# A change to a kernel

A Trainium2 kernel in Tile for eight cores. Each change is traced through the code before it is run; then its result is given, and at the end why.

## The inputs

From the reference program:

~~~python
kernel_name = 'mk_xattn_ffn_d1_seqx_r8_af38a8'
~~~

The reference program's inputs, by name, type and shape, before any split over the cores:

~~~text
x: bfloat16 [16, 256, 128]
ctx_1024: bfloat16 [16, 1601, 128]
L0_xattn_q_w: bfloat16 [128, 128]
L0_xattn_q_b: bfloat16 [128]
L0_xattn_k_w: bfloat16 [128, 128]
L0_xattn_k_b: bfloat16 [128]
L0_xattn_v_w: bfloat16 [128, 128]
L0_xattn_v_b: bfloat16 [128]
L0_xattn_o_w: bfloat16 [128, 128]
L0_xattn_o_b: bfloat16 [128]
L0_ffn_router_w: bfloat16 [8, 128]
L0_ffn_w1: bfloat16 [8, 128, 512]
L0_ffn_w2: bfloat16 [8, 512, 128]
~~~

## The kernel

This version passes the check below. Lines that stand in the diff are not repeated here, as marked.

~~~python
import ml_dtypes
import numpy as np
from concourse import bass, mybir
from concourse.libnrt import CoreAddress, get_dma_mask_from_physical, logical_to_physical_core_id
F32 = mybir.dt.float32
BF = mybir.dt.bfloat16
I32 = mybir.dt.int32
AF = mybir.ActivationFunctionType
ALU = mybir.AluOpType
AX = mybir.AxisListType
ET = mybir.EngineType
NEG = -30000.0
SCALE = 8.0 ** -0.5
CAP = 1281.0
SAFE = 160.0
BIG = 3.0e38
def input_shard_spec():
    ax = ("core_a", "core_b", "hbm")
    return {"x": (ax, None, None), "ctx_1024": (ax, None, None)}
def _pack(cols):
    off, parts, n = {}, [], 0
    for k, a in cols.items():
        off[k] = (n, a.shape[1])
        n += a.shape[1]
        parts.append(a)
    return np.concatenate(parts, 1).astype(ml_dtypes.bfloat16), off
def _consts():
    p = np.arange(128)
    A, B = {}, {}
    pos = np.arange(256, dtype=np.float32)
    freq = 1.0 / 10000.0 ** (np.arange(4, dtype=np.float32) / 4)
    ang = pos[None, :] * freq[(p % 4)][:, None]
    sign = np.where(p % 8 < 4, -1.0, 1.0)[:, None]
    A["cos"] = np.cos(ang)
    A["sin"] = np.sin(ang) * sign
    A["hm"] = np.repeat((np.arange(4)[None, :] == ((p // 8) % 4)[:, None]).astype(float), 64, axis=1)
    A["hb"] = (np.arange(16)[None, :] == (p // 8)[:, None]).astype(float)
    m = np.zeros((128, 2, 2, 128))
    j = np.arange(128)
    for v in range(2):
        for hf in range(2):
            i = (32 * hf + p % 32)[:, None]
            ok = ((j < 64) & (j >= i) & (v == 0)) | ((j >= 64) & (j - 64 <= i))
            m[:, v, hf] = np.where(ok, 0.0, NEG)
    B["mask"] = m.reshape(128, 512)
    B["irep"] = (np.arange(32)[None, :] == (p % 32)[:, None]).astype(float)
    B["triu"] = (p[:, None] < p[None, :]).astype(float)
    B["ones"] = np.ones((128, 128))
    e = np.zeros((4, 32))
    for hh in range(4):
        e[hh, 8 * hh : 8 * hh + 8] = 1.0
    B["eo"] = np.broadcast_to(e.reshape(1, 128), (128, 128))
    mq = np.zeros((128, 2, 128))
    i = (p % 64)[:, None]
    for v in range(2):
        ok = ((j < 64) & (j >= i) & (v == 0)) | ((j >= 64) & (j - 64 <= i))
        mq[:, v] = np.where(ok, 0.0, NEG)
    B["mq"] = mq.reshape(128, 256)
    return _pack(A), _pack(B)
def kernel(tc, ins, outs):
    nc = tc.nc
    x, ctx = ins["x"], ins["ctx_1024"]
    out = outs[0]
    (caA, offA), (caB, offB) = _consts()
    tabA = nc.inline_tensor(caA, name="tabA")
    tabB = nc.inline_tensor(caB, name="tabB")
    rmask = np.zeros((8, 64), np.float32)
    for r in range(8):
        for q in range(8):
            rmask[r, q * 8 : q * 8 + 8] = 1.0 if q < r else 0.0
    rtab = nc.inline_tensor(rmask, name="rtab")
# ... lines 72 to 98 stand in the diff
        nc.scalar.dma_start(out=wn[:, 0, :], in_=ins["L0_xattn_q_w"][:, :])
        nc.sync.dma_start(out=cA[:], in_=tabA[:, :])
        nc.sync.dma_start(out=wn[:, 2, :], in_=ins["L0_xattn_v_w"][:, :])
# ... lines 102 to 146 stand in the diff
        xn = sb.tile([128, 4, 128], BF, name="xn")
        st = sb.tile([128, 4, 6], F32, name="st")
        mv = sb.tile([128, 4, 2], F32, name="mv")
        rs = sb.tile([128, 4], F32, name="rs")
        qr = sb.tile([128, 2, 256], BF, name="qr")
        qx = sb.tile([128, 2, 4, 4, 64], BF, name="qx")
        sq = sb.tile([128, 2, 2, 256], BF, name="sq")
        ra = sb.tile([128, 2, 2, 2, 256], BF, name="ra")
# ... lines 155 to 233 stand in the diff
            cp(
                vx[:, b].rearrange("k t g x -> k (t g) x").rearrange("k a (h x) -> k a h x", x=40)[:, :, :, 0:8],
                pv[:].rearrange("k t g h d -> k (t g) h d"),
            )
        maskv = C("mask").rearrange("p (v f k) -> p v f k", v=2, f=2)
# ... lines 239 to 287 stand in the diff
                            start=True,
                            stop=True,
                        )
# ... lines 291 to 310 stand in the diff
                flag[0:1, b : b + 1], engines=[ET.PE, ET.DVE, ET.Pool], min_val=0, max_val=128
            )[1]
            with tc.If(rv < 128, preferred_fallthrough_block=False):
                true_max(b)
# ... lines 315 to 353 stand in the diff
        st2 = sb.tile([128, 4, 6], F32, name="st2")
# ... lines 355 to 363 stand in the diff
        M = sb.tile([128, 4, 8], BF, name="M")
        sh = sb.tile([128, 4], F32, name="sh")
# ... lines 366 to 637 stand in the diff
        finv = fin[:].rearrange("p i d -> p (i d)")
        def region(piece, t, r):
            if piece == "b0":
                return (t[:, r, 0], finv[:, 0:256])
            if piece == "b1j0":
                return (t[:, r, 1, 0:128], finv[:, 256:384])
            return (t[:, r, 1, 128:256], finv[:, 384:512])
        with tc.collective(replica_groups=groups, shared_outs=[alls[:]], sems=4) as cc:
            for stage in ((0,), (1,), (2, 3)):
                for arm in tc.SwitchCoreId([ET.Pool], n=128):
                    lg0 = arm.logical - arm.logical % 8
                    rank = arm.logical % 8
                    t_phys = logical_to_physical_core_id(lg0)
                    if rank == 0:
                        if stage[0] == 0:
                            cc.wait_entry_barrier(synchronizes=[])
                        for k in stage:
                            piece, rr = pieces[k]
                            tot = 0
                            for r in range(rr.start, rr.stop):
                                m = get_dma_mask_from_physical(logical_to_physical_core_id(lg0 + r), t_phys)
                                tot += bin(m).count("1")
                            cc.wait_inc(cc.sems[k], tot, acquire=[region(piece, alls, rr)[0]])
                    else:
                        t = CoreAddress.from_physical(t_phys)
                        for k in stage:
                            piece, rr = pieces[k]
                            if rr.start <= rank < rr.stop:
                                dst, src = region(piece, alls, rank)
                                cc.remote_dma(
                                    dst,
                                    src,
                                    remote_sem=cc.sems[k],
                                    pid=t.pnc,
                                    routing_id=t.rid,
                                    dma_engine_mask=get_dma_mask_from_physical(arm.pa.phys, t_phys),
                                )
        ov = out.rearrange("(r b) (p j) d -> b p r (j d)", b=2, j=2)
        nc.sync.dma_start(out=ov[0, :, 1:8], in_=alls[:, 1:8, 0])
        for b in range(2):
            nc.scalar.dma_start(
                out=out[b].rearrange("(p j) d -> p j d", j=2), in_=fin[:, 2 * b : 2 * b + 2, :]
            )
        nc.sync.dma_start(out=ov[1, :, 1:4], in_=alls[:, 1:4, 1])
        nc.sync.dma_start(out=ov[1, :, 4:8], in_=alls[:, 4:8, 1])
~~~

## The check

Each version is built for the chip and then run in the instruction-level simulator with its race detector on. The run must end, and the outputs must be finite and agree with the reference within bounds. A version can fail by a data race, a semaphore race, a deadlock, NaN or inf, wrong values, a read of memory that it has not written, or a refusal by the build. The simulator fills memory that was never written with NaN and refuses most reads of bytes that still belong to an earlier tile. Tile gives a tile its slot at its first write; tiles of one tag take their slots in the order in which the code first writes them, while other ready work may be reordered; a deadlock over slots is found when the kernel is built. The race detector takes semaphore waits and drains, with what follows from them, as order. Queue order serves between TensorE's matmuls and transposes, except in the row-tile case below; on another engine it does not order a compute instruction's write after an earlier compute instruction's read, whatever the distance. It also counts as data races, when nothing orders them, two engines on one PSUM bank and 32-partition quadrant, reads included; two matmuls from different row tiles of one tiling mode into one bank and quadrant; and two Pool instructions in which different Q7 cores both read or both write the same 16 partitions, the cores being counted from each operand's start partition. A wait on an engine's compute instruction covers its earlier compute instructions. Most reads of SBUF or PSUM bytes last written under another tensor's name are refused, padding included.

## Change 1, to the kernel above

~~~diff
--- before.py
+++ after.py
@@ -72,27 +72,32 @@
     groups = [list(range(8))]
     with (
         tc.sbuf_pool(name="sb", bufs=1) as sb,
-        tc.psum_pool(name="pbig", bufs=3) as pbig,
+        tc.psum_pool(name="pbig", bufs=1) as pbig,
         tc.psum_pool(name="psm", bufs=2) as psm,
+        tc.manual_schedule(engines={ET.PE, ET.Activation, ET.DVE, ET.Pool}),
     ):
+        V, P_, T = nc.vector, nc.gpsimd, nc.tensor
         nc.scalar.preload_act_table_set("natural_log_exp_and_others")
         xt = sb.tile([128, 2, 2, 128], BF, name="xt")
         ct = sb.tile([128, 2, 2, 128], BF, name="ct")
         cA = sb.tile([128, caA.shape[1]], BF, name="cA")
         cB = sb.tile([128, caB.shape[1]], BF, name="cB")
         wn = sb.tile([128, 4, 128], BF, name="wn")
-        bcol = sb.tile([128, 4], BF, name="bcol")
-        obr = sb.tile([1, 128], BF, name="obr")
         rwn = sb.tile([8, 128], BF, name="rwn")
         w1 = sb.tile([128, 8, 512], BF, name="w1")
         w2 = sb.tile([128, 8, 4, 128], BF, name="w2")
         rm = sb.tile([1, 8, 8], F32, name="rm")
+        brow = sb.tile([1, 4, 2, 128], BF, name="brow")
         def C(k):
             if k in offA:
                 a, n = offA[k]
                 return cA[:, a : a + n]
             a, n = offB[k]
             return cB[:, a : a + n]
+        def big(tag, shape, name):
+            return pbig.tile(shape, F32, name=name, tag=tag)
+        def sm(shape, name, dt=F32):
+            return psm.tile(shape, dt, name=name, tag="sm")
         nc.sync.dma_start(out=xt[:], in_=x.rearrange("b (p j) d -> p b j d", j=2))
         nc.scalar.dma_start(out=ct[:], in_=ctx[:, 0:256, :].rearrange("b (p j) d -> p b j d", j=2))
         nc.sync.dma_start(out=wn[:, 1, :], in_=ins["L0_xattn_k_w"][:, :])
@@ -102,45 +107,60 @@
         nc.sync.dma_start(out=cB[:], in_=tabB[:, :])
         nc.sync.dma_start(out=wn[:, 3, :], in_=ins["L0_xattn_o_w"][:, :])
         w1d, w2d = ins["L0_ffn_w1"], ins["L0_ffn_w2"]
-        pid = nc.sync.partition_id()
-        nc.sync.dma_start(out=rm[:].rearrange("o a b -> o (a b)"), in_=rtab[bass.ds(pid, 1), :])
         for q in range(2):
             nc.sync.dma_start(out=w1[:, 4 * q : 4 * q + 4, :], in_=w1d[4 * q : 4 * q + 4].rearrange("e h f -> h e f"))
         for q in range(2):
             nc.sync.dma_start(
                 out=w2[:, 4 * q : 4 * q + 4], in_=w2d[4 * q : 4 * q + 4].rearrange("e (p c) h -> p e c h", c=4)
             )
-        ident = sb.tile([128, 128], BF, name="ident")[:]
+        pid = nc.sync.partition_id()
+        nc.sync.dma_start(out=rm[:].rearrange("o a b -> o (a b)"), in_=rtab[bass.ds(pid, 1), :])
+        idp = sb.tile([128, 256], BF, name="idp")
+        ident = idp[:, 0:128]
+        wz = sb.tile([128, 512], BF, name="wz")
         vx = sb.tile([128, 2, 4, 4, 160], BF, name="vx")
         ctxT = sb.tile([128, 2, 320], BF, name="ctxT")
         kT = sb.tile([128, 2, 320], BF, name="kT")
         epsc = sb.tile([128, 1], F32, name="epsc")
         alls = sb.tile([128, 8, 2, 256], BF, name="alls")
-        mhalf = sb.tile([128, 2], F32, name="mhalf")
         lgp = sb.tile([128, 4, 16], F32, name="lgp")
         rep = sb.tile([128, 4, 8], F32, name="rep")
         onef = sb.tile([1, 128], F32, name="onef")
-        vbb = sb.tile([128, 128], BF, name="vbb")
-        brow = sb.tile([1, 2, 2, 128], BF, name="brow")
         onr = sb.tile([1, 256], BF, name="onr")
-        for i, k in ((1, "k"), (0, "q")):
-            nc.gpsimd.dma_start(out=brow[:, i, 0, :], in_=ins[f"L0_xattn_{k}_b"].rearrange("(o d) -> o d", o=1))
-        def bias_load(i):
-            k = "kqvo"[i]
-            nc.gpsimd.dma_start(out=bcol[:, i : i + 1], in_=ins[f"L0_xattn_{k}_b"].rearrange("(p o) -> p o", o=1))
-        nc.gpsimd.memset(ident, 0.0)
-        nc.gpsimd.affine_select(
+        mhalf = sb.tile([128, 2], F32, name="mhalf")
+        ebase = sb.tile([128, 2, 128], F32, name="ebase")
+        U32 = mybir.dt.uint32
+        V.memset(wz[:].bitcast(U32), 0)
+        V.memset(idp[:].bitcast(U32), 0)
+        def row_load(k, i):
+            P_.dma_start(out=brow[:, i, 0, :], in_=ins[f"L0_xattn_{k}_b"].rearrange("(o d) -> o d", o=1))
+        row_load("k", 1)
+        row_load("q", 0)
+        P_.affine_select(
             out=ident, in_=ident, compare_op=ALU.not_equal, fill=1.0, base=0, pattern=[[-1, 128]], channel_multiplier=1
         )
-        bias_load(2)
-        bias_load(3)
-        nc.gpsimd.dma_start(out=obr[:], in_=ins["L0_xattn_o_b"].rearrange("(o d) -> o d", o=1))
-        nc.gpsimd.dma_start(out=rwn[:], in_=ins["L0_ffn_router_w"][:, :])
-        nc.vector.memset(onr[:], 1.0)
-        nc.vector.memset(ctxT[:, :, 0:64], 0.0)
-        nc.vector.memset(kT[:, :, 0:64], 0.0)
-        nc.vector.memset(epsc[:], 1e-5)
-        nc.vector.memset(vx[:, 0].rearrange("p b c d -> p (b c d)").bitcast(mybir.dt.uint32), 0)
+        P_.affine_select(
+            out=idp[:, 128:256].rearrange("p (a h e) -> p a h e", h=2, e=4),
+            in_=idp[:, 128:256].rearrange("p (a h e) -> p a h e", h=2, e=4),
+            compare_op=ALU.not_equal,
+            fill=1.0,
+            base=-4,
+            pattern=[[-8, 16], [4, 2], [-1, 4]],
+            channel_multiplier=1,
+        )
+        row_load("v", 2)
+        row_load("o", 3)
+        P_.dma_start(out=rwn[:], in_=ins["L0_ffn_router_w"][:, :])
+        P_.memset(ebase[:], float(np.exp(SCALE)))
+        V.memset(epsc[:], 1e-5)
+        V.memset(onr[:], 1.0)
+        V.memset(ctxT[:, :, 0:64], 0.0)
+        V.memset(kT[:, :, 0:64], 0.0)
+        V.memset(vx[:, 0].rearrange("p b c d -> p (b c d)").bitcast(U32), 0)
+        V.memset(lgp[:], BIG)
+        V.memset(rep[:], BIG)
+        V.memset(onef[:], 1.0)
+        V.memset(mhalf[:], -0.5)
         wT = sb.tile([128, 2, 256], BF, name="wT")
         wvo = sb.tile([128, 2, 128], BF, name="wvo")
         xnT = sb.tile([128, 2, 256], BF, name="xnT")
@@ -155,79 +175,104 @@
         ke = sb.tile([128, 2, 256], BF, name="ke")
         hmv = C("hm").rearrange("p (h q) -> p h q", h=4)
         csv = cA[:, 0:512].rearrange("p (v s) -> p v s", v=2)
-        def ctx_T(b):
-            pc = psm.tile([128, 2, 128], BF, name=f"pc{b}", tag="sm")
+        wps = big("C", [128, 2, 512], "wps")
+        def warm(dst, n=1):
+            for _ in range(n):
+                T.matmul(dst, wz[:, 0:128], wz[:], start=True, stop=True, skip_group_check=True)
+        def tiles(b):
+            return (2 * b, 2 * b + 1)
+        def bsl(b):
+            return slice(2 * b, 2 * b + 2)
+        def ctx_T(b, cp):
+            pc = sm([128, 2, 128], f"pc{b}", BF)
             for j in range(2):
-                nc.tensor.transpose(pc[:, j, :], ct[:, b, j, :], ident)
-            nc.scalar.copy(ctxT[:, b, 64:320].rearrange("d (p j) -> d j p", j=2), pc[:])
-        def ln1_stats(b):
-            for i in (2 * b, 2 * b + 1):
-                nc.vector.bn_stats(st[:, i, :], xt[:, b, i % 2, :])
-            for i in (2 * b, 2 * b + 1):
-                nc.vector.bn_aggr(mv[:, i, :], st[:, i, :])
+                T.transpose(pc[:, j, :], ct[:, b, j, :], ident)
+            cp(ctxT[:, b, 64:320].rearrange("d (p j) -> d j p", j=2), pc[:])
+        def ln1_bn(b):
+            for i in tiles(b):
+                V.bn_stats(st[:, i, :], xt[:, b, i % 2, :])
+        def ln1_aggr(b):
+            for i in tiles(b):
+                V.bn_aggr(mv[:, i, :], st[:, i, :])
         def ln1_rs(b):
-            bs = slice(2 * b, 2 * b + 2)
-            nc.scalar.activation(rs[:, bs], mv[:, bs, 1], AF.Ln, bias=epsc[:], scale=1.0)
-            nc.scalar.activation(rs[:, bs], rs[:, bs], AF.Exp, scale=-0.5)
+            nc.scalar.activation(rs[:, bsl(b)], mv[:, bsl(b), 1], AF.Ln, bias=epsc[:], scale=1.0)
+            nc.scalar.activation(rs[:, bsl(b)], rs[:, bsl(b)], AF.Exp, scale=-0.5)
         def ln1_apply(b, eng):
-            for i in (2 * b, 2 * b + 1):
+            for i in tiles(b):
                 eng.tensor_scalar(
                     xn[:, i, :], xt[:, b, i % 2, :], mv[:, i, 0:1], rs[:, i : i + 1], ALU.subtract, ALU.mult
                 )
-        def x_T(b):
-            px = psm.tile([128, 2, 128], BF, name=f"px{b}", tag="sm")
+        def x_T(b, cp):
+            px = sm([128, 2, 128], f"px{b}", BF)
             for j in range(2):
-                nc.tensor.transpose(px[:, j, :], xn[:, 2 * b + j, :], ident)
-            nc.scalar.copy(xnT[:, b, :].rearrange("d (p j) -> d j p", j=2), px[:])
-        def bias_mm(pq, i):
-            for v in range(2):
-                nc.tensor.matmul(
-                    pq[:, v, :], brow[:, i, v, :], onr[:], start=(v == 0), stop=False, skip_group_check=True
-                )
+                T.transpose(px[:, j, :], xn[:, 2 * b + j, :], ident)
+            cp(xnT[:, b, :].rearrange("d (p j) -> d j p", j=2), px[:])
         def proj(pq, i, rhs):
             for v in range(2):
-                nc.tensor.matmul(
-                    pq[:, v, :], wT[:, i, 128 * v : 128 * v + 128], rhs, start=False, stop=True, skip_group_check=True
+                T.matmul(
+                    pq[:, v, :],
+                    wT[:, i, 128 * v : 128 * v + 128],
+                    rhs,
+                    start=(v == 0),
+                    stop=False,
+                    skip_group_check=True,
                 )
+            for v in range(2):
+                T.matmul(pq[:, v, :], brow[:, i, v, :], onr[:], start=False, stop=True, skip_group_check=True)
         def rope(eng, src, i, b, dst, cs):
             eng.tensor_tensor(ra[:, i, b, :, cs], src[:, :, cs], csv[:, :, cs], ALU.mult)
             eng.tensor_tensor(dst, ra[:, i, b, 0, cs], ra[:, i, b, 1, cs], ALU.add)
         def expand_q(b, t0, t1):
             n = t1 - t0
             src = qr[:, b, 64 * t0 : 64 * t1].rearrange("p (t q) -> p t q", q=64)
-            nc.vector.tensor_tensor(
+            V.tensor_tensor(
                 qx[:, b, t0:t1],
                 src.unsqueeze(2).to_broadcast([128, n, 4, 64]),
                 hmv.unsqueeze(1).to_broadcast([128, n, 4, 64]),
                 ALU.mult,
             )
         flag = sb.tile([1, 2], I32, name="flag")
-        def check_mm(b):
-            pn = psm.tile([128, 512], F32, name=f"pn{b}", tag="sm")
+        pns, oks = {}, {}
+        def squares(b):
+            V.tensor_tensor(sq[:, 0, b], kT[:, b, 64:320], kT[:, b, 64:320], ALU.mult)
+            V.tensor_tensor(sq[:, 1, b], qr[:, b], qr[:, b], ALU.mult)
+        def check_a(b):
+            pn = pns[b] = sm([128, 512], f"pn{b}")
             for i in range(2):
                 for j in range(2):
-                    nc.tensor.matmul(
+                    T.matmul(
                         pn[:, 16 * (2 * i + j) : 16 * (2 * i + j) + 16],
                         sq[:, i, b, 128 * j : 128 * j + 128],
                         C("hb"),
                         start=True,
                         stop=True,
                     )
+        def check_b(b):
             mx = sb.tile([128, 1], F32, name=f"mx{b}")
-            ok = sb.tile([128, 1], BF, name=f"ok{b}")
-            nc.vector.tensor_reduce(mx[:], pn[:, 0:64], axis=AX.X, op=ALU.max)
-            nc.vector.tensor_scalar(ok[:], mx[:], SAFE, None, ALU.is_le)
-            nc.tensor.matmul(pn[0:1, 256:257], ok[:], C("ones")[:, 0:1], start=True, stop=True)
-            nc.vector.tensor_copy(flag[:, b : b + 1], pn[0:1, 256:257])
+            ok = oks[b] = sb.tile([128, 1], BF, name=f"ok{b}")
+            V.tensor_reduce(mx[:], pns[b][:, 0:64], axis=AX.X, op=ALU.max)
+            V.tensor_scalar(ok[:], mx[:], SAFE, None, ALU.is_le)
+        def check_c(b):
+            T.matmul(pns[b][0:1, 256:257], oks[b][:], C("ones")[:, 0:1], start=True, stop=True)
+            V.tensor_copy(flag[:, b : b + 1], pns[b][0:1, 256:257])
         def v_mm(b):
-            pv = psm.tile([128, 4, 4, 4, 8], F32, name=f"pv{b}", tag="sm")
+            pv = sm([128, 4, 4, 4, 8], f"pv{b}")
+            T.matmul(
+                pv[:].rearrange("k t g h d -> k t (g h d)"),
+                onr[:, 0:128],
+                brow[:, 2, 0, :].unsqueeze(1).to_broadcast([1, 4, 128]),
+                start=True,
+                stop=False,
+                skip_group_check=True,
+            )
             for t in range(4):
-                nc.tensor.matmul(
+                T.matmul(
                     pv[:, t].rearrange("k g h d -> k (g h d)"),
                     ctxT[:, b, 64 * t : 64 * t + 128],
                     wvo[:, 0, :],
-                    start=True,
+                    start=False,
                     stop=True,
+                    skip_group_check=True,
                 )
             return pv
         def v_evac(b, pv, cp):
@@ -239,49 +284,52 @@
         mqv = C("mq").rearrange("p (v k) -> p v k", v=2)
         irep, eo = C("irep"), C("eo")
         Pt, Sd = {}, {}
-        def scores(b, tp):
-            S = [pbig.tile([128, 2, 2, 4, 64], F32, name=f"S{b}{tp}{gp}", tag="big") for gp in range(2)]
-            for ti in range(2):
-                t = 2 * tp + ti
-                for g in range(4):
-                    r = slice(32 * g, 32 * g + 32)
-                    nc.tensor.matmul(
-                        S[g // 2][:, g % 2, ti],
-                        kT[r, b, 64 * t : 64 * t + 128],
-                        qx[r, b, t],
-                        start=(ti == 0),
-                        stop=False,
-                        skip_group_check=True,
-                    )
+        def mask_mm(b, tp, gp):
+            S = Sd[b, tp, gp] = big("AB"[gp], [128, 2, 2, 4, 64], f"S{b}{tp}{gp}")
             for ti in range(2):
                 for half in range(2):
                     v = 1 if (tp == 0 and ti == 0) else 0
-                    for g in range(4):
-                        r = slice(32 * g, 32 * g + 32)
-                        nc.tensor.matmul(
-                            S[g // 2][:, g % 2, ti, :, 32 * half : 32 * half + 32],
+                    for gi in range(2):
+                        r = slice(32 * (2 * gp + gi), 32 * (2 * gp + gi) + 32)
+                        T.matmul(
+                            S[:, gi, ti, :, 32 * half : 32 * half + 32],
                             maskv[r, v, half, :],
                             irep[r, :].unsqueeze(1).to_broadcast([32, 4, 32]),
-                            start=False,
-                            stop=(half == 1 and ti == 1),
+                            start=(half == 0 and ti == 0),
+                            stop=False,
                             skip_group_check=True,
                         )
-            Sd[b, tp] = S
-        def exps(b, tp):
-            S = Sd[b, tp]
-            for gp in range(2):
-                P = sb.tile([128, 2, 2, 4, 64], BF, name=f"P{b}{tp}{gp}")
-                Pt[b, tp, gp] = P
-                nc.scalar.activation(P[:], S[gp][:], AF.Exp, scale=SCALE)
-        ebase = sb.tile([128, 2, 128], F32, name="ebase")
+        def kq_mm(b, tp, gp):
+            S = Sd[b, tp, gp]
+            for ti in range(2):
+                t = 2 * tp + ti
+                for gi in range(2):
+                    r = slice(32 * (2 * gp + gi), 32 * (2 * gp + gi) + 32)
+                    T.matmul(
+                        S[:, gi, ti],
+                        kT[r, b, 64 * t : 64 * t + 128],
+                        qx[r, b, t],
+                        start=False,
+                        stop=(ti == 1),
+                        skip_group_check=True,
+                    )
+        def exps(b, tp, gp):
+            P = Pt[b, tp, gp] = sb.tile([128, 2, 2, 4, 64], BF, name=f"P{b}{tp}{gp}")
+            nc.scalar.activation(P[:], Sd[b, tp, gp][:], AF.Exp, scale=SCALE)
+        def scores(b, tp, gp):
+            mask_mm(b, tp, gp)
+            kq_mm(b, tp, gp)
+            exps(b, tp, gp)
         def true_max(b):
+            QR = sm([128, 4, 128], "QR")
+            Q = QR[:, 0:2, :]
+            R = QR[:, 2:3, :].rearrange("p a c -> p (a c)").bitcast(BF).rearrange("p (a c) -> p a c", a=2)
             for t in range(4):
                 v = 1 if t == 0 else 0
                 for g in range(4):
                     r = slice(32 * g, 32 * g + 32)
-                    Q = psm.tile([128, 2, 128], F32, name="Q", tag="sm")
                     for hp in range(2):
-                        nc.tensor.matmul(
+                        T.matmul(
                             Q[:, hp, :],
                             qx[r, b, t, 2 * hp : 2 * hp + 2, :].rearrange("p h q -> p (h q)"),
                             kT[r, b, 64 * t : 64 * t + 128],
@@ -291,20 +339,15 @@
                     m = sb.tile([128, 2], F32, name="fm", tag="fm", bufs=2)
                     D = sb.tile([128, 2, 128], F32, name="fd", tag="fd", bufs=2)
                     E = sb.tile([128, 2, 128], BF, name="fe", tag="fe", bufs=2)
-                    nc.vector.tensor_tensor(
-                        D[:], Q[:], mqv[:, v, :].unsqueeze(1).to_broadcast([128, 2, 128]), ALU.add
-                    )
-                    nc.vector.tensor_reduce(m[:], D[:], axis=AX.X, op=ALU.max)
-                    nc.vector.tensor_tensor(
-                        D[:], D[:], m[:].unsqueeze(2).to_broadcast([128, 2, 128]), ALU.subtract
-                    )
-                    nc.gpsimd.tensor_tensor(E[:], ebase[:], D[:], ALU.pow)
-                    R = psm.tile([128, 2, 128], BF, name="R", tag="sm")
+                    V.tensor_tensor(D[:], Q, mqv[:, v, :].unsqueeze(1).to_broadcast([128, 2, 128]), ALU.add)
+                    V.tensor_reduce(m[:], D[:], axis=AX.X, op=ALU.max)
+                    V.tensor_tensor(D[:], D[:], m[:].unsqueeze(2).to_broadcast([128, 2, 128]), ALU.subtract)
+                    P_.tensor_tensor(E[:], ebase[:], D[:], ALU.pow)
                     for hp in range(2):
-                        nc.tensor.transpose(R[:, hp, :], E[:, hp, :], ident)
-                    nc.vector.tensor_copy(
+                        T.transpose(R[:, hp, :], E[:, hp, :], ident)
+                    V.tensor_copy(
                         Pt[b, t // 2, g // 2][:, g % 2, t % 2].rearrange("k h q -> k (h q)"),
-                        R[:].rearrange("k a c -> k (a c)"),
+                        R.rearrange("k a c -> k (a c)"),
                     )
         def guard(b):
             (rv,) = nc.values_load_multi_w_load_instructions(
@@ -315,39 +358,36 @@
         cn = sb.tile([128, 2, 256], BF, name="cn")
         cds = {}
         def pv_den(b, tp):
-            if tp == 0:
-                cds[b] = psm.tile([128, 2, 256], F32, name=f"cd{b}", tag="sm")
-            cd = cds[b]
+            cd = cds["t"][:, b].rearrange("p (v s) -> p v s", v=2)
+            for hh in range(4):
+                for g in range(4):
+                    T.matmul(
+                        cd[32 * g : 32 * g + 32, 1, 128 * tp : 128 * tp + 128],
+                        eo[:, 32 * hh : 32 * hh + 32],
+                        Pt[b, tp, g // 2][:, g % 2, :, hh, :],
+                        start=(tp == 0 and hh == 0),
+                        stop=False,
+                        skip_group_check=True,
+                    )
             for hh in range(4):
                 for ti in range(2):
                     t = 2 * tp + ti
                     for g in range(4):
-                        nc.tensor.matmul(
+                        T.matmul(
                             cd[32 * g : 32 * g + 32, 0, 64 * t : 64 * t + 64],
                             vx[:, b, t, g, 32 * hh : 32 * hh + 32],
                             Pt[b, tp, g // 2][:, g % 2, ti, hh, :],
-                            start=(tp == 0 and ti == 0 and hh == 0),
-                            stop=False,
+                            start=False,
+                            stop=(tp == 1 and hh == 3 and ti == 1),
                             skip_group_check=True,
                         )
-            for hh in range(4):
-                for g in range(4):
-                    nc.tensor.matmul(
-                        cd[32 * g : 32 * g + 32, 1, 128 * tp : 128 * tp + 128],
-                        eo[:, 32 * hh : 32 * hh + 32],
-                        Pt[b, tp, g // 2][:, g % 2, :, hh, :],
-                        start=False,
-                        stop=(tp == 1 and hh == 3),
-                        skip_group_check=True,
-                    )
         def norm(b, tp):
-            cd = cds[b]
+            cd = cds["t"][:, b].rearrange("p (v s) -> p v s", v=2)
             ts = slice(128 * tp, 128 * tp + 128)
             rd = sb.tile([128, 128], F32, name=f"rd{b}{tp}")
-            nc.vector.reciprocal(rd[:], cd[:, 1, ts])
-            nc.vector.tensor_tensor(cn[:, b, ts], cd[:, 0, ts], rd[:], ALU.mult)
+            V.reciprocal(rd[:], cd[:, 1, ts])
+            V.tensor_tensor(cn[:, b, ts], cd[:, 0, ts], rd[:], ALU.mult)
         x1 = sb.tile([128, 4, 128], F32, name="x1")
-        hf = sb.tile([128, 4, 128], F32, name="hf")
         hb = sb.tile([128, 4, 128], BF, name="hb")
         hT = sb.tile([128, 2, 256], BF, name="hT")
         acc = sb.tile([128, 4, 128], F32, name="acc")
@@ -355,9 +395,10 @@
         mv2 = sb.tile([128, 4, 2], F32, name="mv2")
         ve = sb.tile([128, 4], F32, name="ve")
         rs2 = sb.tile([128, 4], F32, name="rs2")
-        xb = sb.tile([128, 4, 128], F32, name="xb")
-        obc = sb.tile([128, 1], F32, name="obc")
+        r1 = sb.tile([128, 4], F32, name="r1")
+        m1 = sb.tile([128, 4], F32, name="m1")
         x1T = sb.tile([128, 2, 256], F32, name="x1T")
+        rwT = sb.tile([128, 8], BF, name="rwT")
         rcT = sb.tile([128, 8], F32, name="rcT")
         m8 = sb.tile([128, 4, 8], F32, name="m8")
         mr = sb.tile([128, 4, 16], F32, name="mr")
@@ -366,272 +407,258 @@
         Gp = sb.tile([128, 4, 8], F32, name="Gp")
         def cnj(b):
             return cn[:, b, :].rearrange("d (p j) -> d j p", j=2)
-        def tiles(b):
-            return (2 * b, 2 * b + 1)
-        def bsl(b):
-            return slice(2 * b, 2 * b + 2)
-        def x1T_mm(b):
-            pt = psm.tile([128, 2, 128], F32, name=f"pt{b}", tag="sm")
-            nc.tensor.matmul(pt[:], wvo[:, 1, :], cnj(b), start=True, stop=False, skip_group_check=True)
+        def router_rows():
+            prw = sm([128, 8], "prw")
+            T.matmul(prw[:], rwn[:], ident[0:8, 0:8], start=True, stop=False, skip_group_check=True)
+            V.tensor_scalar(rwT[:], prw[:], -1.0 / 128, None, ALU.mult)
+            T.matmul(prw[:], C("ones"), rwT[:], start=False, stop=True, skip_group_check=True)
+            V.tensor_copy(rcT[:], prw[:])
+        pops = {}
+        def x1_pre(b):
+            pp = pops[b] = sm([128, 2, 2, 128], f"po{b}")
+            kw = dict(stop=False, skip_group_check=True)
+            T.matmul(pp[:, 0], ident, xt[:, b], start=True, **kw)
+            T.matmul(
+                pp[:, 0], onr[:, 0:128], brow[:, 3, 0, :].unsqueeze(1).to_broadcast([1, 2, 128]), start=False, **kw
+            )
+            T.matmul(pp[:, 1], brow[:, 3, 0, :], onr[:], start=False, **kw)
             for j in range(2):
-                nc.tensor.matmul(pt[:, j, :], xt[:, b, j, :], ident, start=False, stop=True, skip_group_check=True)
-            nc.vector.tensor_scalar(x1T[:, b, :], pt[:].rearrange("d j p -> d (j p)"), obc[:], None, ALU.add)
+                T.matmul(pp[:, 1, j], xt[:, b, j, :], ident, start=False, **kw)
+        def x1_mm(b):
+            pp = pops[b]
+            kw = dict(start=False, stop=True, skip_group_check=True)
+            for j in range(2):
+                T.matmul(pp[:, 0, j], cnj(b)[:, j, :], wvo[:, 1, :], **kw)
+            T.matmul(pp[:, 1], wvo[:, 1, :], cnj(b), **kw)
+        def x1_evac(b):
+            V.tensor_copy(x1[:, bsl(b)], pops[b][:, 0])
+        def x1T_evac(b, cp):
+            cp(x1T[:, b, :].rearrange("d (j p) -> d j p", j=2), pops[b][:, 1])
         def logit_mm(b):
-            pl = psm.tile([128, 2, 8], F32, name=f"pl{b}", tag="sm")
+            pl = sm([128, 2, 8], f"pl{b}")
             for j in range(2):
-                nc.tensor.matmul(pl[:, j, :], x1T[:, b, 128 * j : 128 * j + 128], rcT[:], start=True, stop=True)
+                T.matmul(pl[:, j, :], x1T[:, b, 128 * j : 128 * j + 128], rcT[:], start=True, stop=True)
             return pl
-        def top_a(b, pl):
-            nc.vector.tensor_copy(lgp[:, bsl(b), 0:8], pl[:])
-            for i in tiles(b):
-                nc.vector.max(m8[:, i, :], lgp[:, i, 0:8])
-        def top_b(b):
-            nc.vector.tensor_copy(rep[:, bsl(b), 0:2], m8[:, bsl(b), 0:2])
-            for i in tiles(b):
-                nc.vector.match_replace(
+        def top_cp(b, pl):
+            V.tensor_copy(lgp[:, bsl(b), 0:8], pl[:])
+        def top(b):
+            for i in tiles(b):
+                V.max(m8[:, i, :], lgp[:, i, 0:8])
+            V.tensor_copy(rep[:, bsl(b), 0:2], m8[:, bsl(b), 0:2])
+            for i in tiles(b):
+                V.match_replace(
                     out=mr[:, i, :], in_to_replace=rep[:, i, :], in_values=lgp[:, i, :], imm_value=-BIG
                 )
-            nc.vector.tensor_scalar(M[:, bsl(b)], mr[:, bsl(b), 0:8], -BIG, 0.5, ALU.is_equal, ALU.mult)
-        def x1_mm(b):
-            po = psm.tile([128, 2, 128], F32, name=f"po{b}", tag="sm")
-            for j in range(2):
-                nc.tensor.matmul(po[:, j, :], cnj(b)[:, j, :], wvo[:, 1, :], start=True, stop=True)
-            nc.vector.tensor_tensor(x1[:, bsl(b)], po[:], xb[:, bsl(b)], ALU.add)
+            V.tensor_scalar(M[:, bsl(b)], mr[:, bsl(b), 0:8], -BIG, 0.5, ALU.is_equal, ALU.mult)
         def ln2_stats(b):
             for i in tiles(b):
-                nc.vector.bn_stats(st2[:, i, :], x1[:, i, :])
-            for i in tiles(b):
-                nc.vector.bn_aggr(mv2[:, i, :], st2[:, i, :])
+                V.bn_stats(st2[:, i, :], pops[b][:, 0, i % 2])
+            for i in tiles(b):
+                V.bn_aggr(mv2[:, i, :], st2[:, i, :])
         def ln2_rs(b):
-            nc.gpsimd.tensor_scalar(ve[:, bsl(b)], mv2[:, bsl(b), 1], 1e-5, None, ALU.add)
-            nc.gpsimd.tensor_tensor(rs2[:, bsl(b)], ve[:, bsl(b)], mhalf[:], ALU.pow)
+            P_.tensor_scalar(ve[:, bsl(b)], mv2[:, bsl(b), 1], 1e-5, None, ALU.add)
+            P_.tensor_tensor(rs2[:, bsl(b)], ve[:, bsl(b)], mhalf[:], ALU.pow)
         def ln2_apply(b):
             for i in tiles(b):
-                nc.vector.tensor_scalar(
+                V.tensor_scalar(
                     hb[:, i, :], x1[:, i, :], mv2[:, i, 0:1], rs2[:, i : i + 1], ALU.subtract, ALU.mult
                 )
-        def h_T(b):
-            ph = psm.tile([128, 2, 128], BF, name=f"ph{b}", tag="sm")
+        def h_T(b, cp):
+            ph = sm([128, 2, 128], f"ph{b}", BF)
             for j in range(2):
-                nc.tensor.transpose(ph[:, j, :], hb[:, 2 * b + j, :], ident)
-            nc.vector.tensor_copy(hT[:, b, :].rearrange("d (j p) -> d j p", j=2), ph[:])
+                T.transpose(ph[:, j, :], hb[:, 2 * b + j, :], ident)
+            cp(hT[:, b, :].rearrange("d (j p) -> d j p", j=2), ph[:])
         def acc_init(b):
-            for i in tiles(b):
-                nc.gpsimd.tensor_scalar(
-                    hf[:, i, :], x1[:, i, :], mv2[:, i, 0:1], rs2[:, i : i + 1], ALU.subtract, ALU.mult
+            P_.tensor_scalar(r1[:, bsl(b)], rs2[:, bsl(b)], 1.0, None, ALU.add)
+            P_.tensor_tensor(m1[:, bsl(b)], rs2[:, bsl(b)], mv2[:, bsl(b), 0], ALU.mult)
+            for i in tiles(b):
+                P_.tensor_scalar(
+                    acc[:, i, :], x1[:, i, :], r1[:, i : i + 1], m1[:, i : i + 1], ALU.mult, ALU.subtract
                 )
-            nc.gpsimd.tensor_tensor(acc[:, bsl(b)], x1[:, bsl(b)], hf[:, bsl(b)], ALU.add)
         def gate_a(b):
-            nc.vector.tensor_reduce(sh[:, bsl(b)], m8[:, bsl(b), 0:2], axis=AX.X, op=ALU.add)
-            nc.vector.tensor_scalar(sh[:, bsl(b)], sh[:, bsl(b)], 0.5, None, ALU.mult)
-            for i in tiles(b):
-                nc.vector.tensor_scalar(
+            V.tensor_reduce(sh[:, bsl(b)], m8[:, bsl(b), 0:2], axis=AX.X, op=ALU.add)
+            V.tensor_scalar(sh[:, bsl(b)], sh[:, bsl(b)], 0.5, None, ALU.mult)
+            for i in tiles(b):
+                V.tensor_scalar(
                     Gp[:, i, :], lgp[:, i, 0:8], sh[:, i : i + 1], rs2[:, i : i + 1], ALU.subtract, ALU.mult
                 )
         def gate_b():
             nc.scalar.activation(Gp[:], Gp[:], AF.Tanh)
-            nc.vector.scalar_tensor_tensor(Gp[:], Gp[:], 1.0, M[:], ALU.add, ALU.mult)
+            V.scalar_tensor_tensor(Gp[:], Gp[:], 1.0, M[:], ALU.add, ALU.mult)
         w1v = w1[:].rearrange("h e (p c) -> h e c p", c=4)
         fin = sb.tile([128, 4, 128], BF, name="fin")
         G = sb.tile([128, 4, 8], F32, name="G")
         hids = {}
         def mm1(b, e):
-            H = pbig.tile([128, 4, 256], F32, name="H", tag="big")
+            H = big("ABC"[(8 * b + e) % 3], [128, 4, 256], "H")
             for c in range(4):
-                nc.tensor.matmul(H[:, c, :], w1v[:, e, c, :], hT[:, b, :], start=True, stop=True)
+                T.matmul(H[:, c, :], w1v[:, e, c, :], hT[:, b, :], start=True, stop=True)
             hid = sb.tile([128, 4, 256], BF, name="hid", tag="hid", bufs=16)
             nc.scalar.activation(hid[:], H[:], AF.Silu)
             hids[b, e] = hid
         def mm2(b, e, js, O=None):
             hid = hids[b, e]
             if O is None:
-                O = psm.tile([128, len(js), 128], F32, name="O", tag="sm")
+                O = sm([128, len(js), 128], "O")
             for n, j in enumerate(js):
                 for c in range(4):
-                    nc.tensor.matmul(
+                    T.matmul(
                         O[:, n, :], hid[:, c, 128 * j : 128 * j + 128], w2[:, e, c, :], start=(c == 0), stop=(c == 3)
                     )
             for n, j in enumerate(js):
                 i = 2 * b + j
                 dst = fin if e == 7 else acc
-                nc.vector.scalar_tensor_tensor(
+                V.scalar_tensor_tensor(
                     dst[:, i, :], O[:, n, :], G[:, i, e : e + 1], acc[:, i, :], ALU.mult, ALU.add
                 )
-        V = nc.vector
         lo, hi, al = slice(0, 128), slice(128, 256), slice(0, 256)
-        with tc.manual_schedule(engines={ET.PE, ET.Activation, ET.DVE, ET.Pool}):
-            bp = brow[:].rearrange("o i v (a h d) -> o i v a h d", h=2, d=4)
-            for h in range(2):
-                for i in range(2):
-                    nc.gpsimd.tensor_copy(bp[:, i, 1, :, h, :], bp[:, i, 0, :, 1 - h, :])
-            ln1_stats(0)
-            ln1_rs(0)
-            ctx_T(0)
-            wps = pbig.tile([128, 2, 512], F32, name="wps", tag="big")
-            pk0 = pbig.tile([128, 2, 256], F32, name="pk0", tag="big")
-            pq0 = pbig.tile([128, 2, 256], F32, name="pq0", tag="big")
-            def w_T(i):
-                nc.tensor.matmul(wps[:, i, 0:128], wn[:, i, :], ident, start=True, stop=True)
-                wv = wT[:, i, :].rearrange("d (v a h e) -> d v a h e", v=2, h=2, e=4)
-                nc.scalar.copy(wT[:, i, 0:128], wps[:, i, 0:128])
-                pv_ = wps[:, i, 0:128].rearrange("d (a h e) -> d a h e", h=2, e=4)
-                for h in range(2):
-                    V.tensor_copy(wv[:, 1, :, h, :], pv_[:, :, 1 - h, :])
-            w_T(1)
-            ln1_stats(1)
-            ln1_rs(1)
-            ln1_apply(0, V)
-            w_T(0)
-            x_T(0)
-            bias_mm(pk0, 1)
-            proj(pk0, 1, ctxT[:, 0, 64:320])
-            bias_mm(pq0, 0)
-            proj(pq0, 0, xnT[:, 0, :])
-            ln1_apply(1, nc.gpsimd)
-            rope(V, pk0, 1, 0, kT[:, 0, 64:192], lo)
-            rope(V, pq0, 0, 0, qr[:, 0, lo], lo)
-            expand_q(0, 0, 2)
-            ctx_T(1)
-            pwv = psm.tile([128, 128], F32, name="ps_wv", tag="sm")
-            nc.tensor.matmul(pwv[:], wn[:, 2, :], ident, start=True, stop=True)
-            nc.scalar.copy(wvo[:, 0, :], pwv[:])
-            pk1 = psm.tile([128, 2, 256], F32, name="pk1", tag="sm")
-            bias_mm(pk1, 1)
-            proj(pk1, 1, ctxT[:, 1, 64:320])
-            nc.scalar.copy(ke[:], pk1[:])
-            scores(0, 0)
-            pv0 = v_mm(0)
-            v_evac(0, pv0, nc.scalar.copy)
-            x_T(1)
-            exps(0, 0)
-            rope(nc.gpsimd, ke[:], 1, 1, kT[:, 1, 64:320], al)
-            rope(V, pk0, 1, 0, kT[:, 0, 192:320], hi)
-            rope(V, pq0, 0, 0, qr[:, 0, hi], hi)
-            expand_q(0, 2, 4)
-            scores(0, 1)
-            exps(0, 1)
-            pq1 = psm.tile([128, 2, 256], F32, name="pq1", tag="sm")
-            bias_mm(pq1, 0)
-            proj(pq1, 0, xnT[:, 1, :])
-            nc.gpsimd.tensor_tensor(sq[:, 0, 0], kT[:, 0, 64:320], kT[:, 0, 64:320], ALU.mult)
-            nc.gpsimd.tensor_tensor(sq[:, 1, 0], qr[:, 0], qr[:, 0], ALU.mult)
-            rope(V, pq1, 0, 1, qr[:, 1, al], al)
-            expand_q(1, 0, 4)
-            nc.gpsimd.memset(ebase[:], float(np.exp(SCALE)))
-            nc.gpsimd.memset(mhalf[:], -0.5)
-            check_mm(0)
-            scores(1, 0)
-            nc.gpsimd.tensor_tensor(sq[:, 0, 1], kT[:, 1, 64:320], kT[:, 1, 64:320], ALU.mult)
-            nc.gpsimd.tensor_tensor(sq[:, 1, 1], qr[:, 1], qr[:, 1], ALU.mult)
-            ps3 = psm.tile([128, 128], F32, name="ps_wo", tag="sm")
-            nc.tensor.matmul(ps3[:], wn[:, 3, :], ident, start=True, stop=True)
-            V.tensor_copy(wvo[:, 1, :], ps3[:])
-            guard(0)
-            exps(1, 0)
-            nc.gpsimd.memset(vx[:, 1].rearrange("p b c d -> p (b c d)").bitcast(mybir.dt.uint32), 0)
-            pv_den(0, 0)
-            check_mm(1)
-            scores(1, 1)
-            exps(1, 1)
-            norm(0, 0)
-            pv_den(0, 1)
-            nc.gpsimd.tensor_copy(vbb[:], bcol[:, 2:3].to_broadcast([128, 128]))
-            nc.gpsimd.memset(lgp[:], BIG)
-            nc.gpsimd.memset(rep[:], BIG)
-            nc.gpsimd.memset(onef[:], 1.0)
-            norm(0, 1)
-            pv1 = v_mm(1)
-            v_evac(1, pv1, V.tensor_copy)
-            guard(1)
-            nc.scalar.preload_act_table_set("silu_and_others")
-            pob = psm.tile([128, 512], F32, name="pob", tag="sm")
-            nc.tensor.matmul(pob[:, 0:128], vbb[:], wvo[:, 1, :], start=True, stop=False)
-            nc.tensor.matmul(pob[:, 0:128], C("ones")[0:1, :], obr[:], start=False, stop=True)
-            nc.tensor.matmul(pob[:, 128:129], wvo[:, 1, :], bcol[:, 2:3], start=True, stop=False)
-            nc.tensor.matmul(pob[:, 128:129], ident, bcol[:, 3:4], start=False, stop=True)
-            V.tensor_tensor(
-                xb[:],
-                xt[:].rearrange("p b j d -> p (b j) d"),
-                pob[:, 0:128].unsqueeze(1).to_broadcast([128, 4, 128]),
-                ALU.add,
-            )
-            V.tensor_copy(obc[:], pob[:, 128:129])
-            x1_mm(0)
-            ln2_stats(0)
-            ln2_rs(0)
-            nc.gpsimd.memset(alls[:].rearrange("p a b c -> p (a b c)").bitcast(mybir.dt.uint32), 0)
-            pv_den(1, 0)
-            norm(1, 0)
-            rsum = sb.tile([8, 1], F32, name="rsum")
-            rc = sb.tile([8, 128], F32, name="rc")
-            idf = sb.tile([8, 8], F32, name="idf")
-            V.tensor_reduce(rsum[:], rwn[:], axis=AX.X, op=ALU.add)
-            V.tensor_scalar(rsum[:], rsum[:], 1.0 / 128, None, ALU.mult)
-            V.tensor_scalar(rc[:], rwn[:], rsum[:], None, ALU.subtract)
-            V.tensor_copy(idf[:], ident[0:8, 0:8])
-            prw = psm.tile([128, 8], F32, name="prw", tag="sm")
-            nc.tensor.transpose(prw[:], rc[:], idf[:])
-            V.tensor_copy(rcT[:], prw[:])
-            ln2_apply(0)
-            h_T(0)
+        sc = nc.scalar.copy
+        vc = V.tensor_copy
+        warm(wps[:, 0], 7)
+        ln1_bn(0)
+        ln1_aggr(0)
+        ln1_bn(1)
+        ln1_rs(0)
+        ctx_T(0, vc)
+        T.matmul(wps[:, 0, 0:256], wn[:, 1, :], idp[:], start=True, stop=True)
+        sc(wT[:, 1, :], wps[:, 0, 0:256])
+        T.matmul(wps[:, 0, 256:512], wn[:, 0, :], idp[:], start=True, stop=True)
+        sc(wT[:, 0, :], wps[:, 0, 256:512])
+        ln1_apply(0, V)
+        ln1_aggr(1)
+        bp = brow[:].rearrange("o i v (a h d) -> o i v a h d", h=2, d=4)
+        for h in range(2):
+            vc(bp[:, 0:2, 1, :, h, :], bp[:, 0:2, 0, :, 1 - h, :])
+        pkq0 = big("B", [128, 2, 2, 256], "pkq0")
+        proj(pkq0[:, 0], 1, ctxT[:, 0, 64:320])
+        x_T(0, sc)
+        proj(pkq0[:, 1], 0, xnT[:, 0, :])
+        ln1_rs(1)
+        ctx_T(1, sc)
+        for i in range(2):
+            T.matmul(wps[:, 1, 128 * i : 128 * i + 128], wn[:, 2 + i, :], ident, start=True, stop=True)
+        sc(wvo[:].rearrange("p a b -> p (a b)"), wps[:, 1, 0:256])
+        rope(V, pkq0[:, 0], 1, 0, kT[:, 0, 64:192], lo)
+        rope(V, pkq0[:, 1], 0, 0, qr[:, 0, lo], lo)
+        expand_q(0, 0, 2)
+        pkq1 = big("C", [128, 2, 2, 256], "pkq1")
+        proj(pkq1[:, 0], 1, ctxT[:, 1, 64:320])
+        sc(ke[:], pkq1[:, 0])
+        ln1_apply(1, P_)
+        mask_mm(0, 0, 0)
+        pv0 = v_mm(0)
+        v_evac(0, pv0, sc)
+        kq_mm(0, 0, 0)
+        exps(0, 0, 0)
+        rope(V, pkq0[:, 0], 1, 0, kT[:, 0, 192:320], hi)
+        rope(V, pkq0[:, 1], 0, 0, qr[:, 0, hi], hi)
+        x_T(1, vc)
+        scores(0, 0, 1)
+        proj(pkq1[:, 1], 0, xnT[:, 1, :])
+        expand_q(0, 2, 4)
+        squares(0)
+        rope(P_, ke[:], 1, 1, kT[:, 1, 64:320], al)
+        scores(0, 1, 0)
+        check_a(0)
+        rope(V, pkq1[:, 1], 0, 1, qr[:, 1, al], al)
+        check_b(0)
+        expand_q(1, 0, 4)
+        scores(0, 1, 1)
+        check_c(0)
+        guard(0)
+        scores(1, 0, 0)
+        cds["t"] = big("C", [128, 2, 512], "cd")
+        pv_den(0, 0)
+        scores(1, 0, 1)
+        squares(1)
+        P_.memset(vx[:, 1].rearrange("p b c d -> p (b c d)").bitcast(U32), 0)
+        check_a(1)
+        check_b(1)
+        check_c(1)
+        pv1 = v_mm(1)
+        v_evac(1, pv1, vc)
+        norm(0, 0)
+        pv_den(0, 1)
+        scores(1, 1, 0)
+        norm(0, 1)
+        scores(1, 1, 1)
+        x1_pre(0)
+        x1_mm(0)
+        guard(1)
+        nc.scalar.preload_act_table_set("silu_and_others")
+        ln2_stats(0)
+        ln2_rs(0)
+        x1_evac(0)
+        pv_den(1, 0)
+        x1T_evac(0, vc)
+        router_rows()
+        ln2_apply(0)
+        h_T(0, vc)
+        acc_init(0)
+        mm1(0, 0)
+        mm1(0, 1)
+        norm(1, 0)
         pv_den(1, 1)
+        pl0 = logit_mm(0)
+        top_cp(0, pl0)
         norm(1, 1)
-        x1T_mm(1)
+        x1_pre(1)
+        x1_mm(1)
+        mm1(0, 2)
+        x1T_evac(1, vc)
+        ln2_stats(1)
+        ln2_rs(1)
         pl1 = logit_mm(1)
-        top_a(1, pl1)
-        top_b(1)
-        x1T_mm(0)
-        pl0 = logit_mm(0)
-        top_a(0, pl0)
-        top_b(0)
-        pcnt = psm.tile([1, 8], F32, name="pcnt", tag="sm")
+        top_cp(1, pl1)
+        top(1)
+        top(0)
+        x1_evac(1)
+        pcnt = sm([1, 8], "pcnt")
         for i in range(4):
-            nc.tensor.matmul(pcnt[:], C("ones")[:, 0:1], M[:, i, :], start=(i == 0), stop=(i == 3))
+            T.matmul(pcnt[:], C("ones")[:, 0:1], M[:, i, :], start=(i == 0), stop=(i == 3))
         mine = sb.tile([1, 8], F32, name="mine")
         V.tensor_copy(mine[:], pcnt[:])
         every = sb.tile([1, 8, 8], F32, name="every")
         ev = sb.tile([1, 8, 8], F32, name="ev")
         offs = sb.tile([1, 8], F32, name="offs")
-        acc_init(0)
         with tc.collective(replica_groups=groups, shared_outs=[every[:]], sems=1) as cc:
             (recv,) = cc.sems
             n = cc.remote_dma_broadcast_einops(every[:], mine[:], remote_sem=recv, repeat="R p f -> S p R f")
-            x1_mm(1)
-            ln2_stats(1)
-            ln2_rs(1)
             ln2_apply(1)
-            h_T(1)
+            h_T(1, vc)
+            gate_a(0)
+            gate_a(1)
+            acc_init(1)
+            P_.memset(alls[:].rearrange("p a b c -> p (a b c)").bitcast(U32), 0)
+            mm1(0, 3)
+            mm1(0, 4)
+            gate_b()
+            mm1(0, 5)
+            pr = sm([128, 4, 8], "pr")
+            for b in range(2):
+                for j in range(2):
+                    i = 2 * b + j
+                    terms = [(C("triu"), M[:, 2 * b, :]), (C("triu"), M[:, 2 * b + 1, :])]
+                    if j == 1:
+                        terms.append((ident, M[:, 2 * b, :]))
+                    if b == 1:
+                        terms += [(C("ones"), M[:, 0, :]), (C("ones"), M[:, 1, :])]
+                    for k, (l, r) in enumerate(terms):
+                        T.matmul(pr[:, i, :], l, r, start=(i == 0 and k == 0), stop=False, skip_group_check=True)
             cc.wait_inc(recv, n, acquire=[every[:]])
-        gate_a(0)
-        gate_a(1)
-        gate_b()
-        acc_init(1)
-        pr = psm.tile([128, 4, 8], F32, name="pr", tag="sm")
-        for b in range(2):
-            for j in range(2):
-                i = 2 * b + j
-                terms = [(C("triu"), M[:, 2 * b, :]), (C("triu"), M[:, 2 * b + 1, :])]
-                if j == 1:
-                    terms.append((ident, M[:, 2 * b, :]))
-                if b == 1:
-                    terms += [(C("ones"), M[:, 0, :]), (C("ones"), M[:, 1, :])]
-                for k, (l, r) in enumerate(terms):
-                    nc.tensor.matmul(
-                        pr[:, i, :], l, r, start=(i == 0 and k == 0), stop=False, skip_group_check=True
-                    )
         V.tensor_tensor(ev[:], every[:], rm[:], ALU.mult)
         V.tensor_reduce(offs[:], ev[:].rearrange("o r e -> o e r"), axis=AX.X, op=ALU.add)
-        nc.tensor.matmul(
+        T.matmul(
             pr[:], onef[:], offs[:].unsqueeze(1).to_broadcast([1, 4, 8]), start=False, stop=True, skip_group_check=True
         )
         V.scalar_tensor_tensor(G[:], pr[:], 0.5 * CAP, Gp[:], ALU.is_lt, ALU.mult)
-        for e in range(8):
-            mm1(0, e)
+        mm1(0, 6)
+        mm1(0, 7)
         for e in range(8):
             mm1(1, e)
             mm2(0, e, (0, 1))
         for j in range(2):
-            O8 = pbig.tile([128, 8, 128], F32, name="O8", tag="big")
+            O8 = big("BC"[j], [128, 8, 128], "O8")
             for e in range(8):
                 mm2(1, e, (j,), O8[:, e : e + 1, :])
         pieces = (("b0", slice(1, 8)), ("b1j0", slice(1, 8)), ("b1j1", slice(1, 4)), ("b1j1", slice(4, 8)))
~~~

### Trace

1. The diff in order.
- Pools: `pbig` goes from bufs=3 to bufs=1, and `manual_schedule` now covers the whole body.
- Constants: `brow` grows to [1,4,2,128], `idp` replaces `ident`, `wz` is new, `bcol`, `obr` and `vbb` go, and the memsets move to DVE.
- Helpers: `proj` puts the bias last, `v_mm` takes a bias, `mask_mm` precedes `kq_mm`, `true_max` uses one `QR` tile, and `pv_den` puts denominators first into a shared `cd`.
- Tail helpers: `router_rows`, `x1_pre`/`x1_mm` in one `po` tile, `acc_init` with `r1`/`m1`, H tags "ABC".
- Schedule: the order is rewritten, the `alls` memset moves into the first collective, and O8 takes tags B and C.

2. PSUM space. Tags A, B and C each hold 4 KiB ([128,2,512] F32, [128,4,256], O8 [128,8,128]), which is two banks each, six in all. Tag `sm` has two one-bank slots. The total is 8 of 8 banks, and every `sm` tile is at most 2 KiB: pn 512 fp32, pv 4·4·4·8=512, po 512, QR 512. It fits exactly.

3. Can tags with one slot deadlock? The test is whether each predecessor's last reader is written before the next first write.
- C: wps (last reader `sc(wvo…)`), pkq1 (last reader the rope of `pkq1[:, 1]`), cd (last reader `norm(1, 1)`), H(0,2). `mm1(0, 2)` follows `norm(1, 1)`.
- B: pkq0, whose hi ropes precede `scores(0, 0, 1)`; then S001, S011, S101, S111, H(0,1).
- A: S000, S010, S100, S110, H(0,0). Each has its `exps` before the next `mask_mm`.
- H(1,5), (1,6), (1,7) give 13%3=1 B, 14%3=2 C, 15%3=0 A. O8 on B then C waits only for Silu reads already written.

No cycle.

4. The two `sm` slots in first-write order: pc0, px0, pc1, pv0, px1, pn0, QR, pn1, pv1, po0, QR, prw, ph0, pl0, po1, pl1, pcnt, ph1, pr, O. Each needs one of the two slots to be free.
- QR of guard 0 needs px1, copied out earlier; pn1 needs pn0, whose `flag` copy is earlier.
- QR of guard 1 needs pv1, evacuated before; ph0 needs po0, whose last reader `x1T_evac(0, vc)` is earlier on DVE.
- pcnt needs pl1, whose last reader `top_cp(1, pl1)` is earlier on DVE; pr needs pcnt, copied to `mine`.
- The second O needs pr, and `G` is computed before `mm2` begins.

Program order is therefore a valid execution order.

5. The weight transposes with `idp`. The second half is filled where -4+p-8a+4h-e=0, so p=8a+4(1-h)+e. For a=0, h=0, e=0 it is p=4; for a=15, h=1, e=3 it is p=123. That is the old `1 - h` swap. `wT[:, i]` gets 256 columns in one copy. The DVE memset of `idp` as uint32 precedes both selects, and the two selects touch disjoint columns on the same partitions per core.

6. `brow`: `bp[:, 0:2, 1, :, h, :]` fills v=1 for rows 0 and 1 only. Are rows 2 and 3 at v=1 read? `v_mm` reads `brow[:, 2, 0, :]` and `x1_pre` reads `brow[:, 3, 0, :]`, so never. Row loads for all four exist.

7. Accumulation bits. The Trainium skill's PSUM page says a starting matmul clears the bank's bits over the quadrants written, and later non-starting writes overwrite where clear.
- `proj`: start at v=0 in one 512-column bank, v=1 overwrites, biases add.
- `po`: start at `pp[:, 0]`; `pp[:, 1]` then overwrites with the bias and adds the rest.
- `pv_den`: at tp=0, hh=0 each g starts its own quadrant; numerators and the tp=1 columns find clear bits. `cd[:, 0]` and `cd[:, 1]` are separate banks.
- `mask_mm`: start at half=0, ti=0 for each gi, each gi in its own bank; half=1 and ti=1 columns overwrite, and `kq_mm` adds.

All sums hold.

8. Row tiles. In S, bank gi takes only rows of g=2·gp+gi, so one row tile serves a bank. QR is the doubtful one: does Q of g=1 (rows 32 on) race Q of g=0 in one bank? Between them DVE reads Q, Pool writes E, and PE transposes E into R after waiting for Pool. That transpose wait already follows DVE's read, so the next Q is ordered by semaphores. The K=1 bias matmuls share banks with later row tiles only after DVE or ACT evacuation.

9. Guards: all four `exps` of a batch precede its guard, so `true_max` overwrites written tiles. `ebase`, memset by Pool at the start, precedes both guards.

10. Arithmetic.
- `router_rows`: prw = rwᵀ, then plus ones·(-rwᵀ/128), which is rwᵀ minus its mean. The mean's terms are rounded to bf16, a small shift in logits.
- `acc_init`: x1·(1+rs) − rs·mean equals x1 plus the normalized value.
- The v bias now sits in `pv`, so attention carries it through `wvo[:, 1]`, replacing `vbb` and the v part of `obc`. Padded keys get v = bias, but the mask gives them weight 0.

11. Engine legality. `P_` touches only SBUF: among others `ke`, `xn`, `ve`, `acc`, `vx`, `alls`. DVE's PSUM reads have one PSUM input each (`norm` uses `rd` in SBUF; `G` uses pr and Gp). The R view is 128 fp32 recast to 256 BF, matching E's dtype for the transpose. `mm` shapes such as [128,2,128] against [1,256] agree in element count; the kernel already paired [32,128] with [128,2,64].

12. The `alls` memset now follows the first collective's broadcast. Can a peer's `remote_dma` land on rank 0 before it? Rank 0's Pool issues the memset before `cc.wait_inc(recv…)`, and the second collective declares `shared_outs=[alls[:]]`, so its entry depends on earlier writes of `alls`. The earlier placement had no other printed order than that entry either. The internals of the collective are not printed; the printed lines show no fault.

13. First reads: `rm` is loaded later on sync but before `ev`; `lgp`, `rep`, `onef` and `mhalf` are set on DVE before use; `m1`, `r1` and `rwT` are written just before reading. `wps` warm output is never read before being overwritten by a starting matmul.

14. Weighing: no certain fault is met. The riskiest new access is the `alls` memset against remote writes, closed by the collective's declared shared output; next the single QR bank, closed by the Pool-to-PE wait. The forecast is that the version passes.

Verdict before the run: it passes the check (chance of passing: 77 in 100).

### Result

The version passed the check.

## Why change 1 passed

A near version deadlocked:

~~~text
concourse.bass_interp.DeadlockException: Deadlock detected!
Tile Q_806 (needed by I-805, BassTileConditionalBlock from kernel.py::355) is waiting for a slot of tag 'sm' of pool 'psm' (bufs=2); all of that tag's slots are held by po0_784, pv1_745.
If the tiles on a line above must be live at the same time, raise bufs= for their tag or give some of them another tag.
Core 0, ins I-1031, InstBNStats from kernel.py::453 deadlocked waiting for instruction I-805, BassTileConditionalBlock from kernel.py::355 to start in instruction I-1031
Core 0, ins I-1032, InstBNStats from kernel.py::453 deadlocked waiting for instruction I-1031, InstBNStats from kernel.py::453 to start in instruction I-1032
[cut]
~~~

From that version to this one (the hunks that bear on the fault; 4 others are left out):

~~~diff
--- before.py
+++ after.py
@@ -322,9 +322,11 @@
             exps(b, tp, gp)
         def true_max(b):
+            QR = sm([128, 4, 128], "QR")
+            Q = QR[:, 0:2, :]
+            R = QR[:, 2:3, :].rearrange("p a c -> p (a c)").bitcast(BF).rearrange("p (a c) -> p a c", a=2)
             for t in range(4):
                 v = 1 if t == 0 else 0
                 for g in range(4):
                     r = slice(32 * g, 32 * g + 32)
-                    Q = sm([128, 2, 128], "Q")
                     for hp in range(2):
                         T.matmul(
@@ -574,7 +576,8 @@
         check_b(1)
         check_c(1)
+        pv1 = v_mm(1)
+        v_evac(1, pv1, vc)
         norm(0, 0)
         pv_den(0, 1)
-        pv1 = v_mm(1)
         scores(1, 1, 0)
         norm(0, 1)
@@ -587,5 +590,4 @@
         ln2_rs(0)
         x1_evac(0)
-        v_evac(1, pv1, vc)
         pv_den(1, 0)
         x1T_evac(0, vc)
~~~

The easiest break was the two `sm` slots at `guard(1)`. `x1_pre(0)` has already filled po0, and po0 is still needed by `ln2_stats(0)`, `x1_evac(0)` and `x1T_evac(0, vc)`, all written after the guard. That leaves one slot for `true_max`. It is free because `v_evac(1, pv1, vc)` stands directly after `pv1 = v_mm(1)`, before the guard.

In the near version that evacuation stood after `x1_evac(0)`. The message says the slots are held by po0_784 and pv1_745 while Q_806 of the conditional block waits, and that the BNStats instructions wait for that block to start. DVE's manual order puts pv1's reader behind the block, and the block waits for pv1's slot: a cycle. The deciding rule, which the held slots in the message bear out, is that a slot is free only after its tile's last reader; by the check's text the cycle is found when the kernel is built.

The new single QR tile also lets `true_max` live in one slot. Whether the old Q and R pair could have taken turns in that one slot was not run. The three tags of `pbig`, with one slot each, also hold: each earlier tile's last reader is written before the next first write.

On a chip. No chip run of this version is shown, and a pass in the simulator leaves that open.

The trace in hindsight. The forecast was right. Step 4 decided it: "QR of guard 1 needs pv1, evacuated before".

False steps:
- Step 1, "the memsets move to DVE": not all of them, since `P_.memset(ebase[:], …)` stays on Pool, as step 9 says.
- Step 4, "ph0 needs po0": it needs one free slot, and prw, copied to `rcT` before `ln2_apply(0)`, is finished by then too.
- Step 7, "are separate banks": the code's `cd` is one batch's 512 fp32, so `cd[:, 0]` and `cd[:, 1]` share a bank; batches differ.
- Step 8, "only after DVE or ACT evacuation": `x1_pre` puts K=128 products into the bank right after K=1 ones.
- Step 10, "rounded to bf16, a small shift": `rwn` is bf16 and 1/128 a power of two, so `rwT` is exact barring underflow.

Step 8 also left the R copy against the next Q untested. Step 12 guessed at the collective's entry, and its "before `cc.wait_inc(recv…)`" orders nothing for `alls`: that call only announces a count, for which later accesses of `every` wait. The pass settles the entry for the simulator. It need not settle the R copy, because `true_max` runs only where `rv < 128` and the result does not show that the run entered it.

To carry over. When work is reordered around a conditional block that allocates from a small tag, list the tiles still awaiting a reader after the block; for a block that uses one tile of that tag, as `true_max` does here, at least one slot must be free when the block starts.
